# A change to a kernel

A Trainium2 kernel in raw Bass. Each change is traced through the code before it is run; then its result is given, and at the end why.

## The inputs

The reference program's inputs, by name, type and shape:

~~~text
x: float32 [12500, 16]
src: int32 [400000]
dst: int32 [400000]
edge_attr_3: float32 [400000, 3]
edge_attr_48: float32 [400000, 48]
edge_attr_8: float32 [400000, 8]
node_vec1: float32 [12500, 1]
L0_gnn_W_msg_tp: float32 [16, 8, 16]
L0_gnn_W_msg_lin: float32 [16, 16]
L0_gnn_W_upd_tp: float32 [16, 16, 16]
L0_gnn_W_upd_lin: float32 [16, 16]
L1_gnn_eps1: float32 []
L1_gnn_w1a: float32 [16, 16]
L1_gnn_b1a: float32 [16]
L1_gnn_w1b: float32 [16, 16]
L1_gnn_b1b: float32 [16]
L1_gnn_eps2: float32 []
L1_gnn_w2a: float32 [16, 16]
L1_gnn_b2a: float32 [16]
L1_gnn_w2b: float32 [16, 16]
L1_gnn_b2b: float32 [16]
L2_gnn_W: float32 [16, 16]
L2_gnn_b: float32 [16]
L3_gnn_fc0_w1: float32 [48, 48]
L3_gnn_fc0_b1: float32 [48]
L3_gnn_fc0_w2: float32 [48, 320]
L3_gnn_fc0_b2: float32 [320]
L3_gnn_fc1_w1: float32 [48, 48]
L3_gnn_fc1_b1: float32 [48]
L3_gnn_fc1_w2: float32 [48, 320]
L3_gnn_fc1_b2: float32 [320]
L3_gnn_bn0_gs: float32 [16]
L3_gnn_bn0_bs: float32 [16]
L3_gnn_bn0_gv: float32 [4]
L3_gnn_bn1_gs: float32 [16]
L3_gnn_bn1_bs: float32 [16]
~~~

## The kernel

This version passes the check below. Parts that the changes do not touch are left out, as marked.

~~~python
from contextlib import ExitStack
import concourse.bass as bass
import numpy as np
from concourse import mybir
ALU = mybir.AluOpType
ACT = mybir.ActivationFunctionType
AX = mybir.AxisListType
F32 = mybir.dt.float32
BF16 = mybir.dt.bfloat16
I32 = mybir.dt.int32
FP8 = mybir.dt.float8e4
P = 128
N_NODES = 12500
N_EDGES = 400000
F = 16
DE = 8
DH = 48
NV = 4
VF = 3 * NV
HS, HD = 8, 4
LOG_S, LOG_D = 10, 9
NGS = -(-N_NODES // (HS * P))
NGD = -(-N_NODES // (HD * P))
NB = NGS * NGD
NBLK = NGS * HS
NW = NBLK * F
EPP = N_EDGES // P
# ... lines 28 to 35 stand in the diff
NGR = NT // SB
NTURN = NGR // U
NCHUNK = -(-NT // P)
BANK = 512
LEAD = 24
HW = DH + 1
# ... lines 42 to 45 left out
ROW = 140
L_SRC, L_DST, L_CNT, L_VEC, L_PAIR = range(5)
# ... lines 48 to 50 left out
WS, WD = HS * F, HD * F
# ... lines 52 to 54 left out
WPAIR = HD * F2
Q = 125
QJ = EPP // Q
PB = 8
NIT = P // PB
CONSTS = {}
def build_constants():
# ... lines 62 to 71 left out
    at = 0
# ... lines 73 to 83 left out
class Kernel:
    def __init__(self, nc, ctx, ins, out):
        self.nc, self.ins, self.out, self.ctx = nc, ins, out, ctx
        self.sems = []
        self.rows_d = nc.dram_tensor("edge_rows", (P * NT, ROW), F32, kind="Internal").ap()
        self.meta_d = nc.dram_tensor("edge_index", (P, NSUB * 5 * SUB), F32, kind="Internal").ap()
        self.unit_d = nc.dram_tensor("edge_unit", (P, EPP * 3), F32, kind="Internal").ap()
        self.vec_d = nc.dram_tensor("vector_messages", (P, NT * VF), F32, kind="Internal").ap()
# ... lines 92 to 94 left out
    def c(self, name):
        at, n = CONSTS[name]
        return self.consts[:, at:at + n]
    def sb(self, name, shape, dt=F32, ctx=None):
        return (ctx or self.ctx).enter_context(self.nc.sbuf_tensor(name, shape, dt))
    def ps(self, ctx, name, shape, dt=F32):
        return ctx.enter_context(self.nc.psum_tensor(name, shape, dt))
    def sem(self, name):
        self.sems.append(self.nc.alloc_semaphore(name=name))
# ... lines 104 to 109 left out
def load_constants(K):
    nc = K.nc
    loaded = K.sem("consts_loaded")
    with nc.Block() as block:
        @block.sync
        def _(sp):
            sp.dma_start(K.consts[:], K.ins["consts"]).then_inc(loaded, 16)
            sp.wait_ge(loaded, 16)
def count_edges(K, sort_ctx):
    nc = K.nc
    K.base = K.sb("base", [P, NB], F32, sort_ctx)
    K.end = K.sb("end", [P, NB], F32, sort_ctx)
    with ExitStack() as ctx:
        def sb(name, shape, dt=F32):
            return K.sb(name, shape, dt, ctx)
# ... lines 125 to 128 left out
        src_h, dst_h = sb("src_h", [Q, P, QJ], I32), sb("dst_h", [Q, P, QJ], I32)
        ohs = sb("ohs", [Q, 2, PB // 2, QJ, NGS], BF16)
        ohd = sb("ohd", [Q, 2, PB // 2, QJ, NGD], BF16)
        zeros = sb("zeros", [P, BANK], BF16)
        zerof = sb("zerof", [P, NB])
        ones = sb("ones", [P, P])
        hist = src_h[:].bitcast(F32).rearrange("q p j -> q (p j)")[0:NGD, 0:NGS * P].rearrange(
            "d (s i b w) -> d s i b w", s=NGS, b=4, w=2)
        cnt = sb("cnt", [P, NB])
# ... lines 138 to 144 stand in the diff
        square = meta[:, :, 0, :]
        hist_ps = K.ps(ctx, "hist_ps", [P, 4, BANK])
        cnt_ps = K.ps(ctx, "cnt_ps", [P, BANK])
        tot_ps = K.ps(ctx, "tot_ps", [P, BANK])
# ... lines 149 to 154 left out
        pad_ready, tail_filled, last_ready, last_filled = (K.sem("a_pad_ready"), K.sem("a_tail_filled"),
# ... lines 156 to 160 left out
        rows_v = K.rows_d.rearrange("(p t) c -> p (t c)", p=P)
        TAIL = N_EDGES // P
        block = ctx.enter_context(nc.Block())
        @block.sync
        def _(sp):
            for t, n in ((src_h, "src"), (dst_h, "dst")):
                sp.dma_start(t[:], K.ins[n].rearrange("(p q j) -> q p j", p=P, q=Q)).then_inc(hist_loaded, 16)
            for t, n in ((src_i, "src"), (dst_i, "dst")):
                sp.dma_start(t[:], K.ins[n].rearrange("(p t) -> p t", p=P)).then_inc(idx_loaded, 16)
            sp.dma_start(vec[:].rearrange("p t c -> p (t c)"),
# ... lines 171 to 178 stand in the diff
            sp.wait_ge(tail_filled, n * 16)
            sp.wait_ge(meta_ready, 1)
            sp.dma_start(K.meta_d, meta[:].rearrange("p q c k -> p (q c k)")).then_inc(meta_stored, 16)
            sp.wait_ge(last_ready, 1)
            with sp.Fori(0, NGD) as r:
                vals = nc.values_load_multi_w_load_instructions(
                    last[0:1, bass.ds(r * NGS, NGS)], engines=(mybir.EngineType.SP,), min_val=0, max_val=(NT - 1) * ROW,
# ... lines 186 to 194 stand in the diff
                body(h, h, True)
            with eng.Fori(1, NIT) as turn:
                for h in range(2):
                    body(turn * 2 + h, h, False)
        @block.vector
        def _(v):
            step = Chain(v, dve_step)
            v.memset(pad[:], 0.0).then_inc(pad_ready, 1)
# ... lines 203 to 209 left out
            def one_hot(n, h, first):
                if not first:
                    v.wait_ge(hist_used, n - 1)
                some = bass.ds(n * (PB // 2 * QJ), PB // 2 * QJ)
# ... lines 214 to 232 left out
            for b in range(4):
                ins = v.tensor_copy(hist[:, :, :, b, :].rearrange("d s i w -> d i w s"),
                                    hist_ps[0:NGD, b, 0:NIT * 2 * NGS].rearrange("d (i w s) -> d i w s", w=2, s=NGS))
            ins.then_inc(hist_taken, 1)
            v.wait_ge(turned, 1)
            v.tensor_copy(cnt[:], cnt_ps[:, 0:NB]).then_inc(cnt_taken, 1)
            v.wait_ge(summed, 1)
# ... lines 240 to 249 stand in the diff
            v.wait_ge(act_norm, 1)
            step(v.tensor_scalar(norm, norm, 1e-12, None, ALU.add))
            step(v.reciprocal(norm, norm))
# ... lines 253 to 260 left out
            def step(ins):
                ins.then_inc(pool_step, 1)
# ... lines 263 to 274 left out
        def _(pe):
# ... lines 276 to 278 left out
            def count(turn):
                for h in range(2):
                    pe.wait_ge(ohd_ready, turn * 2 + h + 1)
# ... lines 282 to 298 left out
            pe.matmul(pre_ps[:, 0:NB], K.c("before"), cnt[:], start=True, stop=True).then_inc(summed, 1)
def place_edges(K):
    nc = K.nc
    with ExitStack() as ctx:
        def sb(name, shape, dt=F32):
            return K.sb(name, shape, dt, ctx)
# ... lines 305 to 319 left out
        offs = sb("offs", [P, 2, P], I32)
# ... lines 321 to 324 left out
        loaded = [K.sem(f"b_loaded{s}") for s in range(SLOTS)]
# ... lines 326 to 328 left out
        place_step, placed, copied, measured, filled = (K.sem("b_place_step"), K.sem("b_placed"), K.sem("b_copied"),
# ... lines 330 to 341 left out
        def _(sp):
            def load(q, s, first, turn):
# ... lines 344 to 348 left out
                sp.dma_start(meta[:, s].rearrange("p c k -> p (c k)"),
                             K.meta_d[:, bass.ds(q * (5 * SUB), 5 * SUB)]).then_inc(loaded[s], 16)
                sp.dma_start(unit[:, s].rearrange("p k c -> p (k c)"),
                             K.unit_d[:, bass.ds(q * (3 * SUB), 3 * SUB)]).then_inc(loaded[s], 16)
                sp.dma_start(attr[:, s, :], K.ins["edge_attr_48"].rearrange("(p t) c -> p (t c)", p=P)[
                    :, bass.ds(q * (SUB * DH), SUB * DH)]).then_inc(loaded[s], 16)
                sp.dma_start(a8[:, s, :], K.ins["edge_attr_8"].rearrange("(p t) c -> p (t c)", p=P)[
                    :, bass.ds(q * (SUB * DE), SUB * DE)]).then_inc(loaded[s], 16)
            turns(sp, load)
            sp.wait_ge(offs_ready, 1)
            for n in range(NL):
                first = n % 3 * NCHUNK
# ... lines 361 to 426 left out
        def _(act):
            act.wait_ge(const_ready, 1)
            act.wait_ge(rows_ready, 1)
            def fill(q, s, first, turn):
                act.wait_ge(loaded[s], turn * 64 + 64)
# ... lines 432 to 437 left out
                nc.scalar.copy(rows[:, s, :, C_A8:C_A8 + DE], a8[:, s, :].rearrange("p (k c) -> p k c", c=DE)
                               ).then_inc(copied, 1)
# ... lines 440 to 447 left out
                act.wait_ge(copied, q + 1)
# ... lines 449 to 451 left out
                nc.scalar.activation(lows[:, s, :, 4 * C_LOS:4 * C_LOS + 2 * P], far[:].rearrange("p k s n -> p k (s n)"),
                                     ACT.Relu, scale=-1.0, bias=K.c("one"), saturate=False).then_inc(filled, 1)
            turns(act, fill)
        @block.gpsimd
        def _(pool):
            def landed(turn, b, wrapped):
                pool.wait_ge(scattered[b], (turn - 1 if wrapped else turn) * (16 * SUB) + 16 * SUB)
            def scatter(q, s, first, turn):
                pool.wait_ge(filled, q + 1)
                pool.sem_inc(pool_go, 1)
                pool.wait_ge(placed, q + 1)
                pool.sem_inc(pool_go, 1)
                for k in range(SUB):
                    pool.indirect_dma_start(K.rows_d, bass.IndirectOffsetOnAxis(place[:, s, k:k + 1], axis=0),
                                            rows[:, s, k, :], None).then_inc(scattered[s], 16)
                    if k == 5 and not (first and s == 0):
                        landed(turn, (s - 1) % SLOTS, s == 0)
                        pool.sem_inc(slot_free, 1)
# ... lines 470 to 472 left out
class Group:
    def __init__(self, turn, m):
        at = 0 if turn is None else turn
        self.n, self.use = at * U + m, at + m // U
        self.k = m % U
def run_groups(eng, stages):
    def at(turn, m):
        for lag, stage in stages:
            if turn is not None or 0 <= m - lag < NGR:
                stage(Group(turn, m - lag))
    for m in range(U):
        at(None, m)
    with eng.Fori(1, NTURN) as turn:
        for m in range(U):
            at(turn, m)
    for m in range(NGR, NGR + max(lag for lag, _ in stages)):
        at(None, m)
class Pass:
    def __init__(self, K, name, ctx):
        self.K, self.nc, self.name, self.ctx = K, K.nc, name, ctx
        self.lead = {}
    def sb(self, n, shape, dt=F32):
        return self.K.sb(f"{self.name}_{n}", shape, dt, self.ctx)
# ... lines 496 to 502 left out
    def done(self, eng, s, n):
        eng.wait_ge(s, n + LEAD)
MOST = {L_SRC: (NGS - 1) * WS, L_DST: (NGD - 1) * WD, L_PAIR: (NGD - 1) * WPAIR,
        L_CNT: (NGD - 1) // (BANK // WCNT) * BANK + (BANK // WCNT - 1) * WCNT,
        L_VEC: (NGS - 1) // (BANK // WVEC) * BANK + (BANK // WVEC - 1) * WVEC}
# ... lines 508 to 515 stand in the diff
    def load(self, sp, half, h, first):
# ... lines 517 to 538 stand in the diff
    for h in range(U // CH):
        O.load(sp, h, h, True)
    for k in range(U):
        rows_load(k, k, True)
    with sp.Fori(1, NTURN) as turn:
        for k in range(U):
            if k % CH == 0:
                O.load(sp, turn * (U // CH) + k // CH, k // CH, False)
# ... lines 547 to 552 left out
def copy_pass(K, name, table, acc_out, cnt_out=None):
# ... lines 554 to 556 left out
    PER = BANK // WIDE
    NBANK = -(-NGD // PER)
    C0 = C_OHS
    SLAG, OPG = 2, 2 if counts else 1
    R2, R3 = 2, 3
    with ExitStack() as ctx:
        W = Pass(K, name, ctx)
# ... lines 564 to 567 left out
        ohT = W.sb("ohT", [P, R2, SB * P])
        ohlo = W.sb("ohlo", [P, R3, SB, P])
        masked = W.sb("masked", [P, R2, 2, BANK])
        msg = W.sb("msg", [P, R3, SB, F])
        outer = W.sb("outer", [P, R3, SB, WIDE])
        acc = W.ps("acc", [P, NBANK * BANK])
        turn_ps = W.ps("turn", [P, 2, BANK])
        gps = W.ps("gps", [P, 2, BANK])
        loaded = [W.sem(f"loaded{k}") for k in range(U)]
        W.sp_go, W.pe_go, W.act_go, W.pool_go = (W.sem(f"{e}_go") for e in ("sp", "pe", "act", "pool"))
        ready, flushed = W.sem("ready"), W.sem("flushed")
        turned, copied, gathered, masks, messages = (W.sem("turned"), W.sem("copied"), W.sem("gathered"), W.sem("masks"),
                                                     W.sem("messages"))
        converted, outers, scattered = W.sem("converted"), W.sem("outers"), W.sem("scattered")
        O = Offsets(W, L_SRC, L_CNT if counts else L_DST, SLAG)
        start, done = W.start, W.done
        rows_v = K.rows_d.rearrange("(p t) c -> p t c", p=P)
        block = ctx.enter_context(nc.Block())
        @block.sync
        def _(sp):
            def load(n, k, first):
# ... lines 589 to 595 left out
                sp.dma_start(rows[:, k, :, :], rows_v[:, bass.ds(n * SB, SB), C0:ROW]).then_inc(loaded[k], 16)
            load_loop(W, sp, load, O)
        @block.tensor
        def _(pe):
# ... lines 600 to 602 left out
            def turn(G, h):
                if h == 0:
                    pe.wait_ge(loaded[G.k], G.use * 16 + 16)
                    pe.sem_inc(W.pe_go, 1)
                done(pe, copied, G.n * 2 + h - 1)
                pe.sem_inc(W.pe_go, 1)
                for t in range(4):
                    ins = pe.matmul(turn_ps[:, h, t * P:(t + 1) * P],
                                    lows[:, G.k, h * 4 + t, 4 * (C_LOS - C0):4 * (C_LOS - C0) + P], ident[:],
                                    start=True, stop=True)
                ins.then_inc(turned, 1)
            def gather(G, h):
                if h == 0:
                    O.fetch(pe, G)
                done(pe, copied, G.n * 2 + h + 1)
                done(pe, masks, G.n * 2 + h - 1)
                for t in range(4):
                    ins = pe.matmul(gps[:, h, t * WS:(t + 1) * WS], ohT[:, G.k % R2, (h * 4 + t) * P:(h * 4 + t + 1) * P],
                                    table[:, bass.ds(O.at["gather"][h * 4 + t], WS)], start=True, stop=True)
                ins.then_inc(gathered, 1)
            def scatter(G, h):
                late = isinstance(G.n, int) and G.n + SLAG >= NGR
                if h == 0:
                    if late:
                        O.fetch(pe, Group(None, G.n + SLAG))
                    done(pe, outers, (G.n + 1) * OPG)
                    done(pe, converted, G.n + 1)
                    pe.sem_inc(W.pe_go, 1)
                for t in range(h * 4, h * 4 + 4):
                    ins = pe.matmul(acc[:, bass.ds(O.at["scatter"][t], WIDE)], ohlo[:, G.k % R3, t, :], outer[:, G.k % R3, t, :],
                                    start=False, stop=False, skip_group_check=True)
                if h == 1:
                    ins.then_inc(scattered, 1)
# ... lines 636 to 638 left out
        def _(v):
# ... lines 640 to 642 left out
            def mask(G, h):
                done(v, gathered, G.n * 2 + h + 1)
                v.tensor_tensor(masked[:, G.k % R2, h, :].rearrange("p (t f b) -> p t f b", t=4, f=F),
                                gps[:, h, :].rearrange("p (t f b) -> p t f b", t=4, f=F),
                                rows[:, G.k, h * 4:h * 4 + 4, C_OHS - C0:C_OHS - C0 + HS].unsqueeze(2).to_broadcast(
                                    [P, 4, F, HS]), ALU.mult).then_inc(masks, 1)
            def fold(G):
                done(v, masks, G.n * 2 + 2)
                done(v, outers, (G.n - R3 + 1) * OPG)
                v.tensor_reduce(msg[:, G.k % R3, :, :],
                                masked[:, G.k % R2, :, :].rearrange("p h (t f b) -> p (h t) f b", t=4, f=F), AX.X, ALU.add
                                ).then_inc(messages, 1)
            run_groups(v, [(1, lambda G: mask(G, 0)), (1, lambda G: mask(G, 1)), (1, fold)])
            done(v, scattered, NGR)
            for b in range(NBANK):
                first, n = b * PER, min(PER, NGD - b * PER)
# ... lines 659 to 664 left out
        def _(act):
            start(act, copied, converted)
            def copy_turned(G, h):
                done(act, turned, G.n * 2 + h + 1)
                done(act, gathered, (G.n - R2) * 2 + h + 1)
                nc.scalar.copy(ohT[:, G.k % R2, h * BANK:(h + 1) * BANK], turn_ps[:, h, :]).then_inc(copied, 1)
            def convert(G):
# ... lines 672 to 691 left out
def first_pass(K, name, table, acc_out):
# ... lines 693 to 695 left out
    SLAG = 4
    R2, R3 = 2, 3
    with ExitStack() as ctx:
        W = Pass(K, name, ctx)
# ... lines 700 to 703 left out
        ohT = W.sb("ohT", [P, R2, SB * P])
        ohlo = W.sb("ohlo", [P, R3, SB, P])
        masked = W.sb("masked", [P, R2, BANK])
        xg = W.sb("xg", [P, R3, SB * F])
        xT = W.sb("xT", [P, R2, P])
        prod = W.sb("prod", [P, R2, SB, DE * F])
        tsum = W.sb("tsum", [P, R2, SB * F])
        msg = W.sb("msg", [P, R3, SB, F])
        outer = W.sb("outer", [P, R3, SB, WS])
        acc = W.ps("acc", [P, NBANK * BANK])
        turn_ps = W.ps("turn", [P, BANK])
        gps = W.ps("gps", [P, BANK])
        y_ps = W.ps("y", [P, 2, BANK])
        loaded = [W.sem(f"loaded{k}") for k in range(U)]
        W.sp_go, W.pe_go, W.act_go, W.pool_go = (W.sem(f"{e}_go") for e in ("sp", "pe", "act", "pool"))
        ready = W.sem("ready")
        turned, copied, gathered, masks, folded = (W.sem("turned"), W.sem("copied"), W.sem("gathered"), W.sem("masks"),
                                                   W.sem("folded"))
        x_turned, x_copied, multiplied, products, sums = (W.sem("x_turned"), W.sem("x_copied"), W.sem("multiplied"),
                                                          W.sem("products"), W.sem("sums"))
        messages, converted, outers, scattered = W.sem("messages"), W.sem("converted"), W.sem("outers"), W.sem("scattered")
        O = Offsets(W, L_DST, L_SRC, SLAG)
        start, done = W.start, W.done
        rows_v = K.rows_d.rearrange("(p t) c -> p t c", p=P)
# ... lines 728 to 741 left out
        def _(pe):
# ... lines 743 to 745 left out
            def turn(G, h):
                if h == 0:
                    pe.wait_ge(loaded[G.k], G.use * 16 + 16)
                    pe.sem_inc(W.pe_go, 1)
                done(pe, copied, G.n * 2 + h)
                pe.sem_inc(W.pe_go, 1)
                for t in range(4):
                    ins = pe.matmul(turn_ps[:, t * P:(t + 1) * P],
                                    lows[:, G.k, h * 4 + t, 4 * (C_LOD - C0):4 * (C_LOD - C0) + P], ident[:],
                                    start=True, stop=True)
                ins.then_inc(turned, 1)
            def gather(G):
                O.fetch(pe, G)
                done(pe, copied, G.n * 2 + 2)
                done(pe, masks, G.n)
                for t in range(SB):
                    ins = pe.matmul(gps[:, t * WD:(t + 1) * WD], ohT[:, G.k % R2, t * P:(t + 1) * P],
                                    table[:, bass.ds(O.at["gather"][t], WD)], start=True, stop=True)
                ins.then_inc(gathered, 1)
# ... lines 765 to 775 left out
            def scatter(G, h):
                if h == 0:
                    late = isinstance(G.n, int) and G.n + SLAG >= NGR
                    if late:
                        O.fetch(pe, Group(None, G.n + SLAG))
                    done(pe, outers, G.n + 1)
                    done(pe, converted, G.n + 1)
                    pe.sem_inc(W.pe_go, 1)
                for t in range(h * 4, h * 4 + 4):
                    ins = pe.matmul(acc[:, bass.ds(O.at["scatter"][t], WS)], ohlo[:, G.k % R3, t, :], outer[:, G.k % R3, t, :],
                                    start=False, stop=False, skip_group_check=True)
                if h == 1:
                    ins.then_inc(scattered, 1)
# ... lines 789 to 791 left out
        def _(v):
# ... lines 793 to 801 left out
            def total(G):
                done(v, products, G.n + 1)
                done(v, messages, G.n - R2 + 1)
                v.tensor_reduce(tsum[:, G.k % R2, :].rearrange("p (t f) -> p t f", f=F),
                                prod[:, G.k % R2, :, :].rearrange("p t (f j) -> p t f j", f=F), AX.X, ALU.add
                                ).then_inc(sums, 1)
            def mask(G):
                done(v, gathered, G.n + 1)
                v.tensor_tensor(masked[:, G.k % R2, :].rearrange("p (t f b) -> p t f b", t=SB, f=F),
                                gps[:].rearrange("p (t f b) -> p t f b", t=SB, f=F),
                                rows[:, G.k, :, C_OHD - C0:C_OHD - C0 + HD].unsqueeze(2).to_broadcast([P, SB, F, HD]), ALU.mult
                                ).then_inc(masks, 1)
            def fold(G):
                done(v, masks, G.n + 1)
                done(v, x_turned, G.n - R3 + 1)
                v.tensor_reduce(xg[:, G.k % R3, :].rearrange("p (t f) -> p t f", f=F),
                                masked[:, G.k % R2, :].rearrange("p (t f b) -> p t f b", t=SB, f=F), AX.X, ALU.add
                                ).then_inc(folded, 1)
# ... lines 820 to 823 left out
        def _(act):
            start(act, copied, x_copied, messages, converted)
            def copy_turned(G, h):
                done(act, turned, G.n * 2 + h + 1)
                done(act, gathered, G.n - R2 + 1)
                nc.scalar.copy(ohT[:, G.k % R2, h * BANK:(h + 1) * BANK], turn_ps[:]).then_inc(copied, 1)
            def copy_x(G):
                done(act, x_turned, G.n + 1)
                done(act, multiplied, G.n - R2 + 1)
                nc.scalar.copy(xT[:, G.k % R2, :], y_ps[:, 0, 0:P]).then_inc(x_copied, 1)
            def message(G):
                done(act, sums, G.n + 1)
                done(act, outers, G.n - R3 + 1)
                nc.scalar.activation(msg[:, G.k % R3, :, :].rearrange("p t f -> p (t f)"), tsum[:, G.k % R2, :], ACT.Silu,
                                     scale=float(1.0 / np.sqrt(F * DE))).then_inc(messages, 1)
            def convert(G):
# ... lines 840 to 846 left out
        def _(pool):
            start(pool, outers)
            def spread(G):
                done(pool, messages, G.n + 1)
                done(pool, scattered, G.n - R3 + 1)
                nc.gpsimd.tensor_tensor(outer[:, G.k % R3, :, :].rearrange("p t (a f) -> p t a f", f=F),
                                        rows[:, G.k, :, C_OHS - C0:C_OHS - C0 + HS].unsqueeze(3).to_broadcast([P, SB, HS, F]),
                                        msg[:, G.k % R3, :, :].unsqueeze(2).to_broadcast([P, SB, HS, F]), ALU.mult
                                        ).then_inc(outers, 1)
            run_groups(pool, [(3, spread)])
# ... lines 857 to 864 stand in the diff
    TG = SB // HG
    NQ, NJ = (F + NV, F) if second else (F, F + NV)
    WN = NQ * NJ
    LIST = L_PAIR if second else L_DST
    with ExitStack() as ctx:
        W = Pass(K, name, ctx)
        attrs = W.sb("attrs", [P, U, SB, AW])
        rows = W.sb("rows", [P, U, SB, ROW - AW])
        lows = rows[:].bitcast(FP8)
        ident = W.sb("ident", [P, P], BF16)
# ... lines 875 to 881 stand in the diff
        prod = W.sb("prod", [P, R2, SB, WN])
        msg = W.sb("msg", [P, R3, SB, NJ])
        outer = W.sb("outer", [P, R3, SB, WS])
        if second:
# ... lines 886 to 890 left out
        misc = W.ps("misc", [P, BANK])
        gps = W.ps("gps", [P, BANK])
        w_ps = W.ps("w", [P, 2, BANK])
        loaded = [W.sem(f"loaded{k}") for k in range(U)]
        W.sp_go, W.pe_go, W.act_go, W.pool_go = (W.sem(f"{e}_go") for e in ("sp", "pe", "act", "pool"))
        ready = W.sem("ready")
        turned, copied, a_turned, a_copied, hidden, h_copied = (
            W.sem("turned"), W.sem("copied"), W.sem("a_turned"), W.sem("a_copied"), W.sem("hidden"), W.sem("h_copied"))
        gathered, masks, folded, weights, products, halved, messages = (
            W.sem("gathered"), W.sem("masks"), W.sem("folded"), W.sem("weights"), W.sem("products"), W.sem("halved"),
            W.sem("messages"))
# ... lines 902 to 904 left out
        O = Offsets(W, LIST, L_SRC, SLAG)
        start, done = W.start, W.done
        rows_v = K.rows_d.rearrange("(p t) c -> p t c", p=P)
        fc = 1 if second else 0
        NP = SB // 2
        block = ctx.enter_context(nc.Block())
        @block.sync
        def _(sp):
            def load(n, k, first):
# ... lines 914 to 924 left out
                sp.dma_start(attrs[:, k, :, :], rows_v[:, bass.ds(n * SB, SB), 0:AW]).then_inc(loaded[k], 16)
                sp.dma_start(rows[:, k, :, :], rows_v[:, bass.ds(n * SB, SB), AW:ROW]).then_inc(loaded[k], 16)
# ... lines 927 to 938 left out
        def _(pe):
# ... lines 940 to 942 left out
            def turn(G, h):
                if h == 0:
                    pe.wait_ge(loaded[G.k], G.use * 32 + 32)
                    pe.sem_inc(W.pe_go, 1)
                    done(pe, h_copied, G.n)
                else:
                    done(pe, copied, G.n * 2 + 1)
                pe.sem_inc(W.pe_go, 1)
                for t in range(4):
                    ins = pe.matmul(misc[:, t * P:(t + 1) * P], lows[:, G.k, h * 4 + t, 4 * (C_LOD - AW):4 * (C_LOD - AW) + P], ident[:],
                                    start=True, stop=True)
                ins.then_inc(turned, 1)
            def turn_attributes(G):
                done(pe, copied, G.n * 2 + 2)
                for i in range(NP):
                    ins = pe.transpose(misc[:, i * P:(i + 1) * P], attrs[:, G.k, 2 * i:2 * i + 2, :].rearrange("p t c -> p (t c)"), K.c("ident"))
                ins.then_inc(a_turned, 1)
            def hide(G):
                done(pe, a_copied, G.n + 1)
                pe.matmul(misc[:], K.w1[:, fc, :], aT[:], start=True, stop=True).then_inc(hidden, 1)
# ... lines 963 to 980 stand in the diff
                if h == 0:
                    late = isinstance(G.n, int) and G.n + SLAG >= NGR
                    if late:
                        O.fetch(pe, Group(None, G.n + SLAG))
# ... lines 985 to 987 left out
                for t in range(h * 4, h * 4 + 4):
                    ins = pe.matmul(acc[:, bass.ds(O.at["scatter"][t], WS)], ohlo[:, G.k % R3, t, :], outer[:, G.k % R3, t, :],
                                    start=False, stop=False, skip_group_check=True)
# ... lines 991 to 1001 stand in the diff
            v.memset(zero[:], 0.0)
            v.tensor_copy(ident[:], K.c("ident")).then_inc(ready, 1)
            def contract(G, i):
# ... lines 1005 to 1011 stand in the diff
                                q[:, G.k % R3, 2 * i:2 * i + 2, :].unsqueeze(2).to_broadcast([P, 2, NJ, NQ]), ALU.mult
# ... lines 1013 to 1046 stand in the diff
        def _(act):
            start(act, copied, a_copied, h_copied, converted)
            def copy_turned(G, h):
                done(act, turned, G.n * 2 + h + 1)
                done(act, gathered, (G.n - R2 + 1) * HG)
                nc.scalar.copy(ohT[:, G.k % R2, h * BANK:(h + 1) * BANK], misc[:]).then_inc(copied, 1)
            def copy_attributes(G):
                done(act, a_turned, G.n + 1)
                done(act, hidden, G.n)
# ... lines 1056 to 1069 stand in the diff
            half = NQ // 2
            def halve(G, h):
                done(pool, products, G.n * NP + 2 * h + 2)
                a = prod[:, G.k % R2, 4 * h:4 * h + 4, :].rearrange("p t (j q) -> p t j q", j=NJ)
                nc.gpsimd.tensor_tensor(a[:, :, :, 0:half], a[:, :, :, 0:half], a[:, :, :, half:NQ], ALU.add
                                        ).then_inc(halved, 1)
# ... lines 1076 to 1082 stand in the diff
                nc.gpsimd.tensor_tensor(vecs[:, G.k].rearrange("p t (j c) -> p t j c", c=3),
# ... lines 1084 to 1106 stand in the diff
    PER = BANK // WVEC
    NBANK = -(-NGS // PER)
    R3 = 3
    with ExitStack() as ctx:
        W = Pass(K, name, ctx)
# ... lines 1112 to 1118 left out
        loaded = [W.sem(f"loaded{k}") for k in range(U)]
        W.sp_go, W.pe_go, W.act_go, W.pool_go = (W.sem(f"{e}_go") for e in ("sp", "pe", "act", "pool"))
        ready = W.sem("ready")
        converted, beside, outers, scattered = W.sem("converted"), W.sem("beside"), W.sem("outers"), W.sem("scattered")
        O = Offsets(W, None, L_VEC, 0)
        start, done = W.start, W.done
        rows_v = K.rows_d.rearrange("(p t) c -> p t c", p=P)
        block = ctx.enter_context(nc.Block())
        @block.sync
        def _(sp):
            def load(n, k, first):
# ... lines 1130 to 1136 left out
                sp.dma_start(rows[:, k, :, :], rows_v[:, bass.ds(n * SB, SB), C0:C1]).then_inc(loaded[k], 16)
                sp.dma_start(vecs[:, k].rearrange("p t c -> p (t c)"), K.vec_d[:, bass.ds(n * (SB * VF), SB * VF)]
                             ).then_inc(loaded[k], 16)
            load_loop(W, sp, load, O)
        @block.tensor
        def _(pe):
# ... lines 1143 to 1145 left out
            def scatter(G):
                O.fetch(pe, G)
                done(pe, outers, G.n + 1)
                done(pe, beside, G.n + 1)
                pe.sem_inc(W.pe_go, 1)
                done(pe, converted, G.n + 1)
                for t in range(SB):
                    ins = pe.matmul(acc[:, bass.ds(O.at["scatter"][t], WVEC)], ohlo[:, G.k % R3, t, :],
                                    outer[:, G.k % R3, t, :], start=False, stop=False, skip_group_check=True)
                ins.then_inc(scattered, 1)
            run_groups(pe, [(0, scatter)])
        @block.vector
        def _(v):
            start(v, outers)
            v.memset(zero[:], 0.0).then_inc(ready, 1)
            def spread(G):
                v.wait_ge(loaded[G.k], G.use * 32 + 32)
# ... lines 1163 to 1168 left out
            for b in range(NBANK):
                first, n = b * PER, min(PER, NGS - b * PER)
# ... lines 1171 to 1176 left out
        def _(act):
            start(act, converted)
            def convert(G):
                act.wait_ge(loaded[G.k], G.use * 32 + 32)
# ... lines 1181 to 1187 left out
        def _(pool):
            start(pool, beside)
            def count(G):
                pool.wait_ge(loaded[G.k], G.use * 32 + 32)
# ... lines 1192 to 1201 left out
def setup_nodes(K):
    nc = K.nc
    K.x = K.sb("x", [P, NBLK, F])
    K.acc = K.sb("acc", [P, NW])
    K.keep = K.sb("keep", [P, NBLK, F])
    K.src_count = K.sb("src_count", [P, NBLK])
    K.dst_count = K.sb("dst_count", [P, NBLK])
    K.tab = K.sb("tab", [P, NBLK * F2])
    K.vectors = K.sb("vectors", [P, NBLK, F])
    K.bd = K.sb("bd", [P, len(BDS), P])
    K.vecs = K.sb("vecs", [P, len(VECS), F])
    K.wv = K.sb("wv", [P, 4, DE * F])
    K.w_upd = K.sb("w_upd", [P, UPB, F * F])
    K.w1 = K.sb("w1", [P, 2, P])
    K.w2 = K.sb("w2", [P, 2, (F + NV) * F])
    cleared, loaded, loaded2 = K.sem("n_cleared"), K.sem("n_loaded"), K.sem("n_loaded2")
    whole = N_NODES // P
# ... lines 1219 to 1230 left out
    at, _ = CONSTS["one"]
# ... lines 1232 to 1278 left out
    def __init__(self, K, name, linears=(), functions=(), totals=0):
        self.K, self.nc, self.name = K, K.nc, name
# ... lines 1281 to 1283 left out
        K, n, ctx = self.K, self.name, self.ctx
# ... lines 1285 to 1313 left out
    def total(self):
        self.n_tot += 1
        self.v.sem_inc(self.tot_in, 1)
        self.v.wait_ge(self.tot_out, self.n_tot)
        return self.lin_ps[:, 0:F]
    def start_vector(self, v):
        self.v, self.step = v, Chain(v, self.dve)
# ... lines 1321 to 1327 left out
    def table(self, a, blocks, first=0, width=F, wide=F):
# ... lines 1329 to 1331 left out
        v, step = self.v, self.step
# ... lines 1333 to 1342 left out
        K = self.K
# ... lines 1344 to 1395 left out
        prod = K.sb("n1_prod", [P, 4, F, F], F32, N.ctx)
# ... lines 1397 to 1432 left out
    step = N.step
# ... lines 1434 to 1484 left out
    step = N.step
# ... lines 1486 to 1537 left out
    whole = N_NODES // P
# ... lines 1539 to 1560 left out
        K = Kernel(nc, ctx, ins, out)
# ... lines 1562 to 1613 left out
    ins = {n[3:]: nc.dram_tensor(n, a.shape, mybir.dt.from_np(a.dtype), kind="ExternalInput").ap()
           for n, a in arrays.items()}
# ... lines 1616 to 1619 left out
~~~

## The check

Each version is built for the chip and then run in the instruction-level simulator with its race detector on. The run must end, and the outputs must be finite and agree with the reference within bounds. A version can fail by a data race, a semaphore race, a deadlock, NaN or inf, wrong values, a read of memory that it has not written, or a refusal by the build. The simulator fills memory that was never written with NaN and refuses most reads of bytes that still belong to an earlier tile. The race detector takes semaphore waits and drains, with what follows from them, as order. Queue order serves between TensorE's matmuls and transposes, except in the row-tile case below; on another engine it does not order a compute instruction's write after an earlier compute instruction's read, whatever the distance. It also counts as data races, when nothing orders them, two engines on one PSUM bank and 32-partition quadrant, reads included; two matmuls from different row tiles of one tiling mode into one bank and quadrant; and two Pool instructions in which different Q7 cores both read or both write the same 16 partitions, the cores being counted from each operand's start partition. A wait on an engine's compute instruction covers its earlier compute instructions. Most reads of SBUF or PSUM bytes last written under another tensor's name are refused, padding included.

## Change 1, to the kernel above

~~~diff
--- before.py
+++ after.py
@@ -28,8 +28,8 @@
 SUB = 25
 SLOTS = 5
 NSUB = EPP // SUB
-NT_MAX = (N_EDGES + NB * (P - 1)) // P
-SB = 8
+SB, LOG_SB = 8, 3
+NT_MAX = (N_EDGES + NB * (P - 1)) // P + NGS * (SB - 1)
 U = 6
 CH = 3
 NT = -(-NT_MAX // (SB * U)) * SB * U
@@ -138,7 +138,9 @@
         cnt_i = sb("cnt_i", [P, NB], I32)
         tiles = sb("tiles", [P, NB])
         last_f, last = sb("last_f", [1, NB]), sb("last", [1, NB], I32)
-        pad = sb("pad", [P, 4, ROW])
+        side_f, side = sb("side_f", [1, NGS]), sb("side", [1, NGS], I32)
+        span_f, span_i, fill = sb("span_f", [P, NGS]), sb("span_i", [P, NGS], I32), sb("fill", [P, NGS])
+        pad = sb("pad", [P, SB, ROW])
         norm = sb("norm", [P, EPP])[:]
         norm_q = norm.rearrange("p (q k) -> p q k", k=SUB)
         vec_q = vec[:].rearrange("p (q k) c -> p q k c", k=SUB)
@@ -171,8 +173,8 @@
                          K.ins["edge_attr_3"].rearrange("(p t) c -> p (t c)", p=P)).then_inc(vec_loaded, 16)
             sp.wait_ge(pad_ready, 1)
             n = 0
-            for t in range(TAIL, NT, 4):
-                w = min(4, NT - t) * ROW
+            for t in range(TAIL, NT, SB):
+                w = min(SB, NT - t) * ROW
                 n += 1
                 sp.dma_start(rows_v[:, t * ROW:t * ROW + w], pad[:].rearrange("p t c -> p (t c)")[:, 0:w]
                              ).then_inc(tail_filled, 16)
@@ -186,9 +188,15 @@
                     skip_runtime_bounds_check_because="made on the chip, clamped")[1]
                 for val in vals:
                     sp.dma_start(rows_v[:, bass.ds(val, ROW)], pad[:, 0, :]).then_inc(last_filled, 16)
+            ends = nc.values_load_multi_w_load_instructions(
+                side[0:1, :], engines=(mybir.EngineType.SP,), min_val=0, max_val=(NT - SB) * ROW,
+                skip_runtime_bounds_check_because="made on the chip, clamped")[1]
+            sp.wait_ge(last_filled, NB * 16)
+            for val in ends:
+                sp.dma_start(rows_v[:, bass.ds(val, SB * ROW)], pad[:].rearrange("p t c -> p (t c)")).then_inc(last_filled, 16)
             sp.wait_ge(unit_ready, 1)
             sp.dma_start(K.unit_d, vec[:].rearrange("p t c -> p (t c)")).then_inc(meta_stored, 16)
-            sp.wait_ge(last_filled, NB * 16)
+            sp.wait_ge(last_filled, (NB + NGS) * 16)
             sp.wait_ge(meta_stored, 32)
         def halves(eng, body):
             for h in range(2):
@@ -240,10 +248,19 @@
             step(v.tensor_scalar(cnt_i[:], tot_ps[:, 0:NB], float(P - 1), None, ALU.add))
             step(v.tensor_scalar(cnt_i[:], cnt_i[:], 7, None, ALU.logical_shift_right))
             step(v.tensor_copy(tiles[:], cnt_i[:]))
+            by_src = tiles[:].rearrange("p (s d) -> p s d", d=NGD)
+            step(v.tensor_reduce(span_f[:], by_src, AX.X, ALU.add))
+            step(v.tensor_scalar(span_i[:], span_f[:], float(SB - 1), None, ALU.add))
+            step(v.tensor_scalar(span_i[:], span_i[:], LOG_SB, None, ALU.logical_shift_right))
+            step(v.tensor_copy(fill[:], span_i[:]))
+            step(v.scalar_tensor_tensor(fill[:], fill[:], float(SB), span_f[:], ALU.mult, ALU.subtract))
+            step(v.tensor_tensor(by_src[:, :, NGD - 1], by_src[:, :, NGD - 1], fill[:], ALU.add))
             step(v.tensor_tensor_scan(K.end[:], tiles[:], zerof[:], 0.0, ALU.add, ALU.add))
             step(v.tensor_tensor(K.base[:], K.end[:], tiles[:], ALU.subtract))
             step(v.tensor_scalar(last_f[:], K.end[0:1, :], -1.0, 0.0, ALU.add, ALU.max))
             step(v.tensor_scalar(last[:], last_f[:], float(ROW), None, ALU.mult))
+            step(v.tensor_scalar(side_f[:], K.end[0:1, NGD - 1:NB:NGD], float(-SB), 0.0, ALU.add, ALU.max))
+            step(v.tensor_scalar(side[:], side_f[:], float(ROW), None, ALU.mult))
             v.sem_inc(last_ready, 1)
             step(v.tensor_scalar(K.base[:], K.base[:], float(P), None, ALU.mult))
             step(v.tensor_tensor(K.base[:], K.base[:], pre_ps[:, 0:NB], ALU.add))
@@ -508,8 +525,14 @@
 class Offsets:
     def __init__(self, W, gather, scatter, slag):
         self.W, self.slag, self.steps = W, slag, NGR + slag
-        self.sides = [(s, n) for s, n in (("gather", gather), ("scatter", scatter)) if n is not None]
-        self.buf = W.sb("offs", [1, U // CH, CH, len(self.sides) * SB], I32)
+        self.sides = []
+        width = 0
+        for side, n in (("gather", gather), ("scatter", scatter)):
+            if n is not None:
+                count = 1 if n in (L_SRC, L_VEC) else SB
+                self.sides.append((side, n, width, count))
+                width += count
+        self.buf = W.sb("offs", [1, U // CH, CH, width], I32)
         self.loaded = [W.sem(f"offs_loaded{h}") for h in range(U // CH)]
         self.fetched = W.sem("offs_fetched")
         self.at = {}
@@ -517,22 +540,24 @@
         if not first:
             self.W.done(sp, self.fetched, half - U // CH + 1)
             sp.sem_inc(self.W.sp_go, 1)
-        for s, (side, n) in enumerate(self.sides):
+        for side, n, at, count in self.sides:
             begin = OPAD - (self.slag * SB if side == "scatter" else 0)
-            sp.dma_start(self.buf[0:1, h, :, s * SB:(s + 1) * SB],
+            sp.dma_start(self.buf[0:1, h, :, at:at + count],
                          self.W.K.offs_d[n:n + 1, bass.ds(half * (CH * SB) + begin, CH * SB)].rearrange(
-                             "o (i t) -> o i t", t=SB)).then_inc(self.loaded[h], 16)
+                             "o (i t) -> o i t", t=SB)[:, :, 0:count],
+                         allow_slow_non_contiguous=count == 1).then_inc(self.loaded[h], 16)
     def fetch(self, pe, G):
         h, i = G.k // CH, G.k % CH
         if i == 0:
             pe.wait_ge(self.loaded[h], G.use * (16 * len(self.sides)) + 16 * len(self.sides))
             pe.sem_inc(self.W.pe_go, 1)
         values = self.W.nc.values_load_multi_w_load_instructions(
-            self.buf[0:1, h, i, :], engines=(mybir.EngineType.PE,), min_val=0, max_val=max(MOST[n] for _, n in self.sides),
+            self.buf[0:1, h, i, :], engines=(mybir.EngineType.PE,), min_val=0, max_val=max(MOST[n] for _, n, _, _ in self.sides),
             skip_runtime_bounds_check_because="made on the chip, clamped")[1]
-        for s, (side, n) in enumerate(self.sides):
-            self.at[side] = [self.W.nc.s_assert_within(v, 0, MOST[n], skip_runtime_bounds_check_because="made on the chip, clamped")
-                             for v in values[s * SB:(s + 1) * SB]]
+        for side, n, at, count in self.sides:
+            some = [self.W.nc.s_assert_within(v, 0, MOST[n], skip_runtime_bounds_check_because="made on the chip, clamped")
+                    for v in values[at:at + count]]
+            self.at[side] = some * (SB // count)
         if i == CH - 1:
             pe.sem_inc(self.fetched, 1)
 def load_loop(W, sp, rows_load, O):
@@ -857,8 +882,8 @@
 def tensor_pass(K, name, second, table, acc_out):
     nc = K.nc
     NBANK = -(-NGS * WS // BANK)
-    SLAG = 4
-    R2, R3 = 2, 3
+    SLAG, WLAG = 4, 3
+    R2, R3, RH = 2, 3, 6
     FG = F2 if second else F
     WG = HD * FG
     HG = 2 if second else 1
@@ -875,7 +900,7 @@
         zero = W.sb("zero", [P, BANK], BF16)
         ohT = W.sb("ohT", [P, R2, SB * P])
         aT = W.sb("aT", [P, SB // 2 * P])
-        hT = W.sb("hT", [P, R3, SB // 2 * P])
+        hT = W.sb("hT", [P, RH, SB // 2 * P])
         ohlo = W.sb("ohlo", [P, R3, SB, P])
         masked = W.sb("masked", [P, SB, WG])
         z = W.sb("z", [P, R3, SB, FG])
@@ -963,18 +988,21 @@
             def gather(G, h):
                 if h == 0:
                     O.fetch(pe, G)
-                    done(pe, copied, G.n * 2 + 2)
-                done(pe, masks, G.n * HG + h)
-                for t in range(TG):
-                    ins = pe.matmul(gps[:, t * WG:(t + 1) * WG], ohT[:, G.k % R2, (h * TG + t) * P:(h * TG + t + 1) * P],
-                                    table[:, bass.ds(O.at["gather"][h * TG + t], WG)], start=True, stop=True)
-                ins.then_inc(gathered, 1)
+                done(pe, copied, G.n * 2 + h + 1)
+                if h < HG:
+                    done(pe, masks, G.n * HG + h)
+                for t in range(h * 4, h * 4 + 4):
+                    to = t % TG * WG
+                    ins = pe.matmul(gps[:, to:to + WG], ohT[:, G.k % R2, t * P:(t + 1) * P],
+                                    table[:, bass.ds(O.at["gather"][t], WG)], start=True, stop=True)
+                if t % TG == TG - 1:
+                    ins.then_inc(gathered, 1)
             def edge_weights(G, i):
                 if i == 0:
                     done(pe, h_copied, G.n + 1)
                 done(pe, products, G.n * NP + i)
                 for g in range(2):
-                    ins = pe.matmul(w_ps[:, g, 0:WN], hT[64 * g:64 * g + HW, G.k % R3, i * P:(i + 1) * P],
+                    ins = pe.matmul(w_ps[:, g, 0:WN], hT[64 * g:64 * g + HW, G.k % RH, i * P:(i + 1) * P],
                                     K.w2[64 * g:64 * g + HW, fc, :], start=True, stop=True)
                 ins.then_inc(weights, 1)
             def scatter(G, h):
@@ -991,11 +1019,11 @@
                 if h == 1:
                     ins.then_inc(scattered, 1)
             def weights_of(i):
-                return 2, lambda G: edge_weights(G, i)
-            run_groups(pe, [(0, lambda G: turn(G, 0)), weights_of(0), (0, lambda G: turn(G, 1)), (1, lambda G: gather(G, 0)),
-                            weights_of(1), (0, turn_attributes)] + ([(1, lambda G: gather(G, 1))] if second else []) +
-                       [(1 + SLAG, lambda G: scatter(G, 0)), weights_of(2), (0, hide), (1 + SLAG, lambda G: scatter(G, 1)),
-                        weights_of(3)])
+                return WLAG, lambda G: edge_weights(G, i)
+            run_groups(pe, [(0, lambda G: turn(G, 0)), weights_of(0), (1, lambda G: gather(G, 0)),
+                            (0, lambda G: turn(G, 1)), weights_of(1), (1 + SLAG, lambda G: scatter(G, 0)),
+                            (0, turn_attributes), weights_of(2), (1, lambda G: gather(G, 1)),
+                            (0, hide), weights_of(3), (1 + SLAG, lambda G: scatter(G, 1))])
         @block.vector
         def _(v):
             start(v, masks, folded, products, messages, dotted)
@@ -1005,7 +1033,7 @@
                 done(v, weights, G.n * NP + i + 1)
                 if i == 0:
                     done(v, dotted if second else folded, G.n + 1)
-                    done(v, messages, G.n - R2 + 1)
+                    done(v, messages, (G.n - R2 + 1) * 2)
                 q = zj if second else z
                 v.tensor_tensor(prod[:, G.k % R2, 2 * i:2 * i + 2, :].rearrange("p t (j q) -> p t j q", j=NJ),
                                 w_ps[:, :, 0:WN].rearrange("p t (j q) -> p t j q", j=NJ),
@@ -1013,34 +1041,40 @@
                                 ).then_inc(products, 1)
             def mask(G, h):
                 done(v, gathered, G.n * HG + h + 1)
+                done(v, folded, (G.n - 1) * HG + h + 1)
                 v.tensor_tensor(masked[:, h * TG:(h + 1) * TG, :].rearrange("p t (f b) -> p t f b", f=FG),
                                 gps[:, 0:TG * WG].rearrange("p (t f b) -> p t f b", t=TG, f=FG),
                                 rows[:, G.k, h * TG:(h + 1) * TG, C_OHD - AW:C_OHD - AW + HD].unsqueeze(2).to_broadcast(
                                     [P, TG, FG, HD]), ALU.mult).then_inc(masks, 1)
-            def fold(G):
-                done(v, masks, (G.n + 1) * HG)
+            def fold(G, h):
+                done(v, masks, G.n * HG + h + 1)
                 if second:
                     done(v, vectors, G.n - R3 + 1)
-                v.tensor_reduce(z[:, G.k % R3, :, :], masked[:].rearrange("p t (f b) -> p t f b", f=FG), AX.X, ALU.add
+                v.tensor_reduce(z[:, G.k % R3, h * TG:(h + 1) * TG, :],
+                                masked[:, h * TG:(h + 1) * TG, :].rearrange("p t (f b) -> p t f b", f=FG), AX.X, ALU.add
                                 ).then_inc(folded, 1)
             def dot(G):
                 done(v, vectors, G.n + 1)
                 v.tensor_copy(zj[:, G.k % R3, :, 0:F], z[:, G.k % R3, :, 0:F])
                 v.tensor_reduce(zj[:, G.k % R3, :, F:NQ], zv[:].rearrange("p t (j c) -> p t j c", c=3), AX.X, ALU.add
                                 ).then_inc(dotted, 1)
-            def total(G):
-                done(v, halved, (G.n + 1) * 2)
+            def total(G, h):
+                done(v, halved, G.n * 2 + h + 1)
                 done(v, outers, G.n - R3 + 1)
-                v.tensor_reduce(msg[:, G.k % R3, :, :], prod[:, G.k % R2, :, :].rearrange(
+                v.tensor_reduce(msg[:, G.k % R3, 4 * h:4 * h + 4, :], prod[:, G.k % R2, 4 * h:4 * h + 4, :].rearrange(
                     "p t (j q) -> p t j q", j=NJ)[:, :, :, 0:NQ // 2], AX.X, ALU.add).then_inc(messages, 1)
             def contract_of(i):
-                return 2, lambda G: contract(G, i)
+                return WLAG, lambda G: contract(G, i)
+            def total_of(h):
+                return WLAG + 1, lambda G: total(G, h)
             if second:
-                run_groups(v, [(2, dot), contract_of(0), (1, lambda G: mask(G, 0)), contract_of(1), (3, total),
-                               (1, lambda G: mask(G, 1)), contract_of(2), (1, fold), contract_of(3)])
+                run_groups(v, [(3, dot), contract_of(0), total_of(0), (2, lambda G: fold(G, 0)),
+                               contract_of(1), (1, lambda G: mask(G, 0)),
+                               contract_of(2), total_of(1), (2, lambda G: fold(G, 1)),
+                               contract_of(3), (1, lambda G: mask(G, 1))])
             else:
-                run_groups(v, [contract_of(0), (1, lambda G: mask(G, 0)), contract_of(1), (3, total), contract_of(2),
-                               (1, fold), contract_of(3)])
+                run_groups(v, [contract_of(0), total_of(0), contract_of(1), total_of(1),
+                               contract_of(2), (2, lambda G: fold(G, 0)), contract_of(3), (1, lambda G: mask(G, 0))])
             done(v, scattered, NGR)
             v.tensor_copy(acc_out[:], acc[:, 0:NW])
         @block.scalar
@@ -1056,14 +1090,14 @@
                 nc.scalar.copy(aT[:], misc[:]).then_inc(a_copied, 1)
             def take_hidden(G):
                 done(act, hidden, G.n + 1)
-                done(act, weights, (G.n - R3 + 1) * NP)
-                nc.scalar.activation(hT[:, G.k % R3, :], misc[:], ACT.Relu).then_inc(h_copied, 1)
+                done(act, weights, (G.n - RH + 1) * NP)
+                nc.scalar.activation(hT[:, G.k % RH, :], misc[:], ACT.Relu).then_inc(h_copied, 1)
             def convert(G):
                 done(act, scattered, G.n - R3 + 1)
                 act.sem_inc(W.act_go, 1)
                 nc.scalar.copy(ohlo[:, G.k % R3, :, :], lows[:, G.k, :, 4 * (C_LOS - AW):4 * (C_LOS - AW) + P]).then_inc(converted, 1)
-            run_groups(act, [(0, lambda G: copy_turned(G, 0)), (0, lambda G: copy_turned(G, 1)), (0, copy_attributes), (3, convert),
-                             (0, take_hidden)])
+            run_groups(act, [(0, lambda G: copy_turned(G, 0)), (0, lambda G: copy_turned(G, 1)), (0, copy_attributes),
+                             (0, take_hidden), (4, convert)])
         @block.gpsimd
         def _(pool):
             start(pool, halved, outers, vectors)
@@ -1076,7 +1110,7 @@
             def unit(G):
                 return attrs[:, G.k, :, C_R:C_R + 3].unsqueeze(2).to_broadcast([P, SB, NV, 3])
             def vector_messages(G):
-                done(pool, messages, G.n + 1)
+                done(pool, messages, G.n * 2 + 2)
                 if not (isinstance(G.n, int) and G.n < U):
                     pool.wait_ge(stored[G.k], G.use * 16)
                     pool.sem_inc(W.pool_go, 1)
@@ -1084,23 +1118,23 @@
                                         msg[:, G.k % R3, :, F:NJ].unsqueeze(3).to_broadcast([P, SB, NV, 3]), unit(G), ALU.mult
                                         ).then_inc(vectors, 1)
             def project(G):
-                done(pool, folded, G.n + 1)
+                done(pool, folded, (G.n + 1) * HG)
                 done(pool, dotted, G.n)
                 nc.gpsimd.tensor_tensor(zv[:].rearrange("p t (j c) -> p t j c", c=3),
                                         z[:, G.k % R3, :, F:FG].rearrange("p t (j c) -> p t j c", c=3), unit(G), ALU.mult
                                         ).then_inc(vectors, 1)
             def spread(G):
-                done(pool, messages, G.n + 1)
+                done(pool, messages, G.n * 2 + 2)
                 done(pool, scattered, G.n - R3 + 1)
                 nc.gpsimd.tensor_tensor(outer[:, G.k % R3, :, :].rearrange("p t (a f) -> p t a f", f=F),
                                         rows[:, G.k, :, C_OHS - AW:C_OHS - AW + HS].unsqueeze(3).to_broadcast([P, SB, HS, F]),
                                         msg[:, G.k % R3, :, 0:F].unsqueeze(2).to_broadcast([P, SB, HS, F]), ALU.mult
                                         ).then_inc(outers, 1)
-            first = [(3, lambda G: halve(G, 1)), (2, lambda G: halve(G, 0))]
+            halves = [(WLAG + 1, lambda G: halve(G, 1)), (WLAG, lambda G: halve(G, 0))]
             if second:
-                run_groups(pool, first[0:1] + first[1:] + [(3, spread), (1, project)])
+                run_groups(pool, halves + [(2, project), (WLAG + 1, spread)])
             else:
-                run_groups(pool, first + [(3, vector_messages), (3, spread)])
+                run_groups(pool, halves + [(WLAG + 1, vector_messages), (WLAG + 1, spread)])
 def vector_pass(K, name, acc_out, cnt_out):
     nc = K.nc
     C0, C1 = C_OHS, C_LOD
~~~

### Trace

1. Hunks in order.
 - Constants: `LOG_SB`, `NT_MAX` plus `NGS * (SB - 1)`; every size built on `NT` moves.
 - count_edges buffers: new `side_f`, `side`, `span_f`, `span_i`, `fill`; `pad` goes from 4 to `SB` rows.
 - Tail fill: step `SB`.
 - SP: loads `ends`, 13 more pad DMAs on `last_filled`.
 - DVE: span rounding, `side`.
 - Offsets: source lists keep one entry per group.
 - tensor_pass: `WLAG` 3, `RH` 6, `gather` in two halves, `fold` and `total` in halves, new stage orders on PE, DVE, ACT and Pool; `messages` counts 2 per group, `folded` counts `HG`.

2. Sizes. NGS = 13, NGD = 25, NB = 325. `NT_MAX` was 441275 // 128 = 3447 and becomes 3447 + 91 = 3538. NT = 74·48 = 3552, NGR = 444, NTURN = 74. NCHUNK moves from 27 to 28. `first = n % 3 * NCHUNK` then reaches 56 + 28 = 84, still inside 128. The size of `offs_d` and what is written past the last chunk stand in left-out lines.

3. Does the rounding align groups? `span_f` sums 25 bucket tiles per source; adding 7 and shifting by 3 gives ceil(span/8); `fill*8 - span_f` is 0..7 and goes to bucket (s, 24). The scan follows, so every source block starts and ends on a multiple of 8, and `K.base` subtracts the enlarged `tiles`. For span 261: 268 >> 3 = 33, 264 − 261 = 3. These are exact small integers, with the same dtypes as the `cnt_i` pair. Groups never straddle a source, and the bound of 7 extra tiles per source is what `NT_MAX` adds.

4. Are padding tiles zeroed? The real end of bucket (s, 24) is at least end − 7, so its partly filled tile is at least end − 8. `side` takes `K.end[0:1, 24:325:25]`, 13 columns, minus 8, times 140. The 8-tile DMA covers that range. Tiles after the total lie past TAIL = 3125 and are zeroed by the tail loop: 427 tiles, 54 DMAs, the last 3 wide. Edges are scattered only in place_edges, later.

5. Do the DRAM writes overlap unordered? Tail writes are waited with `tail_filled, n * 16`; the 325 single-tile writes with `sp.wait_ge(last_filled, NB * 16)` = 5200 before the side writes. The 13 side ranges are disjoint where each span is at least 8; about 6800 edges in the smallest source block (212 nodes, if edges are spread evenly) give far more. Value 5200 needs every one of the first increments, and later ones start after it. `side` is written before `v.sem_inc(last_ready, 1)`, through `step`, and SP waits on `last_ready` before reading it.

6. Space in count_edges: growth is 2240 bytes of pad plus about 260. In tensor_pass `hT` goes from 6144 to 12288 bytes. The totals include left-out tensors and cannot be formed; the printed pass buffers are near 104 KB, so no limit is visibly near.

7. Offsets. copy_pass: gather L_SRC at 0 count 1, scatter at 1 count 8, width 9. first_pass and tensor_pass: gather 8, scatter 1. vector_pass: width 1. The scatter start `OPAD - slag*SB` is a multiple of 8 tiles from OPAD, so entry 0 is the group's first tile. `some * (SB // count)` yields 8 entries in both cases. There is still one DMA per side, so 16·len(sides) holds. The [1,3,1] source carries `allow_slow_non_contiguous`; whether the builder knows that argument, the printed lines do not show.

8. PE gather. First variant: TG = 8, WG = 64. h=0 writes columns 0..255 with no increment (3 % 8 ≠ 7); h=1 writes 256..511 and increments. The mask wait stands at h=0 only, before both. Second variant: TG = 4, WG = 112, both halves increment; h=1 waits masks 2n+1, meaning mask(n,0) has read the bank. ohT half h holds tiles 4h..4h+3, matched by `copied` 2n+h+1. Could the late fetch in scatter(m−5,0) replace offsets before gather(m−1,1)? It happens only when m−1 ≥ NGR, where no gather runs.

9. misc bank: PE order remains turn 0, turn 1, attributes, hide; each waits the ACT copy of the one before, and ACT's order is the same. `take_hidden` waits weights (n−5)·4, so group n−6 has left slot k. At n=0 that is −20 + LEAD 24 = 4, still non-negative and met by the start value, if `start` raises each semaphore by LEAD as the other negative waits presume.

10. DVE hazards, where queue order does not protect a write after a read.
 - masked: mask(n,h) now waits folded (n−1)·HG+h+1, exactly the reader of that half.
 - prod: contract(n,0) waits messages 2(n−1), so both totals of n−2 are done.
 - z, first variant: fold(n) at step n+2 overwrites what contract(n−3,3) read at step n. total(n−3,1) at step n+1 waits `halved`, and that halve waited all four products.
 - z, second: dot(n−3) is covered by the `dotted` wait in contract(n−3,0); project by `vectors`.
 - zj: dot(n) at n+3 follows total(n−3,1) likewise.
 - msg: `outers` n−2 covers spread(n−3) and, on Pool's queue, the earlier vector_messages.

11. Is there a cycle in the second variant? At step m Pool runs halve(m−4,1), halve(m−3,0), project(m−2), spread(m−4). DVE runs dot(m−3), contract 0, total(m−4,0), fold(m−2,0), contract 1, mask(m−1,0), contract 2, total(m−4,1), fold(m−2,1), contract 3, mask(m−1,1). total(m−4,0) needs halve(m−4,0) from Pool step m−1; total(m−4,1) needs Pool's first instruction of step m, which needs contract(m−4,3) of step m−1. project needs fold(m−2,1), after that total. PE gather(m−1,1) needs mask(m−1,0), behind only weights 0 and 1, already issued. scatter(m−5,0) needs spread(m−5) at Pool step m−1, which needs total(m−5,1) at DVE step m−1, and convert(m−5) at ACT step m−1. All edges go backward.

12. First variant: mask(m−1,0) is DVE's last stage and gather(m,0) waits it at PE step m+1; contract 3 before it needs weights 3, issued before scatter(m−5,1). halve(m−3,0) needs contract(m−3,1), which follows total(m−4,0), met by the previous Pool step. This closes.

13. Epilogue: scatter lag 5 ≤ U = 6; Group(turn, −5) gives n = 6·turn−5, k = 1, consistent with rings 2, 3 and 6. In the loop's first trip n = 1 follows the prologue's n = 0.

14. Ring slots: spread and convert now run at step n+4, and a load of n+6 must follow them. The SP waits are left out. Semaphores whose meaning changed (`messages`, `folded`) have all their printed uses rescaled: `G.n * 2 + 2`, `(G.n + 1) * HG`. A wait on outers or scattered for n−6 would be met by step n−1, before turn(n).

15. Weighing. No fault was found in the printed lines. The riskiest new access is fold writing `z` two steps after contract's read, closed by total's `halved` wait; next is the extra pad DMA, closed by the `last_filled` wait. Remaining doubt rests on left-out SP waits and offs_d padding. The forecast is a pass.

Verdict before the run: it passes the check (chance of passing: 77 in 100).

### Result

The version passed the check. It also gave the right result on a Trainium2 chip.

## Why change 1 passed

A near version failed with a data race:

~~~text
RaceCondition: Single-core race (core 0)
WRITE(edge_rows) without proper synchronization with prior op WRITE(edge_rows) that updates a_last_filled to 400, but this WRITE only waited on a_last_filled >= 0. Both are SDMA packets (numbered per (queue, engine) ring, over the whole run, in the order their producers registered them): prior is packets on HWDGE queue of SP (qSPDynamicHW) engines 0,1,2,3,4,5,6,7,8,9,10,11,12,13,14,15 (#85 on engine 0); current is packets on HWDGE queue of SP (qSPDynamicHW) engines 0,1,2,3,4,5,6,7,8,9,10,11,12,13,14,15 (#386 on engine 0): same ring (engine 0), but no packet from #85 up to (not including) #386  [cut]
[cut]
~~~

From that version to this one:

~~~diff
--- before.py
+++ after.py
@@ -192,4 +192,5 @@
                 side[0:1, :], engines=(mybir.EngineType.SP,), min_val=0, max_val=(NT - SB) * ROW,
                 skip_runtime_bounds_check_because="made on the chip, clamped")[1]
+            sp.wait_ge(last_filled, NB * 16)
             for val in ends:
                 sp.dma_start(rows_v[:, bass.ds(val, SB * ROW)], pad[:].rearrange("p t c -> p (t c)")).then_inc(last_filled, 16)
@@ -883,5 +884,5 @@
     NBANK = -(-NGS * WS // BANK)
     SLAG, WLAG = 4, 3
-    R2, R3, RH = 2, 3, 4
+    R2, R3, RH = 2, 3, 6
     FG = F2 if second else F
     WG = HD * FG
~~~

The easiest place to break is the new side fill. For each source it writes `SB * ROW` words over the eight tiles ending at `K.end` of bucket (s, 24). The single-tile loop has already issued a write at `last` = end − 1 for that same bucket, so each side write covers a tile that another DMA writes.

Both come from SP. The DMA page states that two DMAs through one queue are not ordered and that only a full completion count orders them. `sp.wait_ge(last_filled, NB * 16)` supplies it: 325 · 16 = 5200, reachable only when all 325 single-tile writes have landed, because no side write has yet been issued.

The near version lacks that line. Its message names a prior WRITE(edge_rows) that takes `a_last_filled` to 400, the 25th write, and a current one that waited for 0. The 25th is index 24, the last bucket of source 0; the current write is likely source 0's side write. Both carry zeros from `pad`, so whether the chip's values would change is not run.

The other differing line, `RH`, plays no part in this message. The rest holds through rescaled waits: `messages` two per group, `folded` `HG` per group, and `masked` guarded by the new wait on `folded`.

The trace in hindsight. The forecast was right. Step 5 decided it: it set the 325 single-tile writes against the 13 side writes and closed the overlap with the 5200 wait, the line the near version lacks. Recounted: NT 3552, NGR 444, 427 tail tiles in 54 DMAs, offset widths 9 and 1, the −20 + 24 = 4 of step 9, and the stage lags of steps 10 to 13 all hold. Steps 2, 6, 9 and 14 rested on left-out lines (`offs_d`, the space total, `start`, SP's load waits), and step 7 left open whether the builder takes `allow_slow_non_contiguous`; the pass settles these for the build and the simulator, and the result reports the chip right as well.

To carry over. When a change adds a DMA that overwrites bytes an earlier DMA from the same queue also writes, look for a wait between them on the earlier writes' full completion count, even if both write the same values.
